# A change to a kernel

A Trainium2 kernel in raw Bass. Each change is traced through the code before it is run; then its result is given, and at the end why.

## The inputs

From the reference program:

~~~python
kernel_name = 'mk_gnn_resnorm_d1_gnn_r32_ce6c53'
~~~

The reference program's inputs, by name, type and shape:

~~~text
x: float32 [3125, 128]
src: int32 [53125]
dst: int32 [53125]
edge_attr_64: float32 [53125, 64]
L0_gnn_u: float32 [1, 4]
L0_gnn_W1: float32 [192, 128]
L0_gnn_b1: float32 [128]
L0_gnn_g1: float32 [128]
L0_gnn_be1: float32 [128]
L0_gnn_W2: float32 [256, 256]
L0_gnn_b2: float32 [256]
L0_gnn_g2: float32 [256]
L0_gnn_be2: float32 [256]
L0_gnn_Wl: float32 [256, 128]
L0_gnn_bl: float32 [128]
~~~

## The kernel

This version passes the check below. Parts that the changes do not touch are left out, as marked.

~~~python
from contextlib import ExitStack
import concourse.bass as bass
from concourse import mybir
F32 = mybir.dt.float32
BF16 = mybir.dt.bfloat16
I32 = mybir.dt.int32
ALU = mybir.AluOpType
ACT = mybir.ActivationFunctionType
AX_X = mybir.AxisListType.X
P = 128
EPS = 1e-5
TINY = 1e-20
TILES = 4
GROUP = TILES * P
U = 4
KEEP = 3
WIN = 64
BEYOND = 64
WIDE = 256
EARLY = 3
QUAD = 32
def gnn_kernel(nc, E, x, xt, src, dst, dst_rows, ea, W1, b1, g1, be1, W2, b2, g2, be2, Wl, bl, out):
    N, F = x.shape
    NI, FE = ea.shape[0], ea.shape[1] // 2
    H2 = W2.shape[1] // P
    NT = 25
    PN = N // NT
    NG = NI * U
    assert F == P and FE * 2 == P and NT * PN == N and H2 == 2
    assert (NG - 1) * GROUP < E <= NG * GROUP
    YROWS = 25 * P
    NB = (N + WIDE) // WIDE
    NAGG = NB * WIDE
    assert NAGG >= N + WIN and NI % 2 == 0
    CH = 4 * PN
    CHUNKS = [(c, min(CH, N - c)) for c in range(0, N, CH)]
    NC = len(CHUNKS)
    DVE_MEAN = 2
    DVE_RELU = 4
    DVE_NORM = [0, 0, 0, 0, 2, 2, 1]
    BATCH = [(t, min(4, NT - t)) for t in range(0, NT, 4)]
    XLOADS = [BATCH[0:1], BATCH[1:2], BATCH[2:4], BATCH[4:]]
    YSAVES = [BATCH[0:2], BATCH[2:4], BATCH[4:6], BATCH[6:]]
    ytab = nc.dram_tensor("ytab", (YROWS, F), F32, kind="Internal").ap()
    h2x_dram = nc.dram_tensor("h2x_dram", (P, H2, N), F32, kind="Internal").ap()
    spill = nc.dram_tensor("spill", (NI, P, TILES * F), F32, kind="Internal").ap()
    rc_dram = nc.dram_tensor("rc_dram", (N,), F32, kind="Internal").ap()
    hot_dram = nc.dram_tensor("hot_dram", (NI, P, U * TILES * WIN), BF16, kind="Internal").ap()
    ctx = ExitStack()
    with ctx:
        def sb(name, shape, dt=F32):
            return ctx.enter_context(nc.sbuf_tensor(name, shape, dt))
        def pb(name, shape):
            return ctx.enter_context(nc.psum_tensor(name, shape, F32))
        def sem(name):
            return ctx.enter_context(nc.semaphore(name))
        GF = TILES * F
        res = sb("res", [P, NI * KEEP * GF])
        work = sb("work", [P, 6, GF])
        away = [work[:, 0, :], work[:, 1, :]]
        folded = work[:, 3, 2 * F:3 * F]
        gdiag = work[:, 3, 3 * F:4 * F]
        mx = work[:, 0:4, :]
        onesf = work[:, 3, F:2 * F]
# ... lines 65 to 70 left out
        hot = [hotb, hotb1]
        hotb2 = work[:, 5, :].bitcast(BF16).rearrange("p (q w) -> p q w", q=U)
        agg = sb("agg", [P, NAGG])
        cnt = sb("cnt", [P, NAGG])
        srci = sb("srci", [P, TILES, NG], I32)
        loc = sb("loc", [P, TILES, NG])
# ... lines 77 to 80 left out
        iota = sb("iota", [P, WIN])
        ones = sb("ones", [P, 1])
        onesb = sb("onesb", [P, P], BF16)
        epsc = sb("epsc", [P, 1])
        col = sb("col", [P, 24])
        cntc = sb("cntc", [P, NT])
        rowc = sb("rowc", [1, 4])
        rowi = sb("rowi", [1, 4], I32)
        RCN = NI // 2 - 5
        XTP = NT // RCN
        RCP = 5
        RCW = N // RCP
        CUTS = [(0, PN // 16 * 16), (PN // 16 * 16, PN)]
        NODEIN = 16 * ((H2 + len(CUTS)) * (RCN + 1) + 3 + 3 * H2)
        TAB = 16 * (len(CUTS) * len(YSAVES) + 1)
# ... lines 96 to 99 left out
        at = NI * KEEP * GF
        def tail(n):
            nonlocal at
            at -= n
            return res[:, at:at + n]
# ... lines 105 to 117 left out
        def head(n):
            nonlocal near
            near += n
            return res[:, near - n:near]
# ... lines 122 to 139 left out
        XP = 10
        XW = XP * NT
        XN = PN // XP
        XLAST = (PN - XN * XP) * NT
        w2x = agg[:, 0:H2 * P]
        h2x = agg[:, 3 * GF:3 * GF + H2 * XW]
        xgt = [agg[:, (1 + k) * GF:(2 + k) * GF] for k in range(2)]
        assert H2 * XW <= 512 and XLAST and XN % 2 == 0 and XN + 1 <= (NI * KEEP * GF - N) // (KEEP * GF) - 1
        psT = [pb(f"psT{i}", [P, 512]) for i in range(2)]
        psH = [pb(f"psH{i}", [P, GF]) for i in range(2)]
        psC = [pb(f"psC{i}", [P, GF]) for i in range(2)]
        psS = pb("psS", [P, 512])
        psX = pb("psX", [P, 512])
        psA = [psH[0], psH[1], psC[0], psC[1]]
        psP = [psH[0], psH[1], psT[0], psC[1]]
        gram = psX[:, 0:F]
        negu = psX[:, 0:F].unsqueeze(1).broadcast_to([P, TILES, F])
        COLS = [(k, min(512, NAGG - k)) for k in range(0, NAGG, 512)]
        psK = [psT[1], psC[0], psH[0]]
        assert NG <= P and WIN * U <= 512
        BANK = [psT[0], psT[1], psS] + psA
# ... lines 161 to 182 left out
        prod_ready = sem("ea_product_ready")
# ... lines 184 to 186 left out
        xg_copied = sem("x_rows_copied")
        h_ready = sem("h_ready")
        h_summed = sem("h_summed")
        grammed = sem("gram_added")
        s_folded = sem("sums_folded")
        spilled = [sem(f"spilled{p}") for p in range(2)]
        hotb_ready = sem("hotb_ready")
        cnt_ps = sem("cnt_psum_ready")
# ... lines 195 to 199 left out
        s_bn1 = sem("bn1_chain")
# ... lines 201 to 205 left out
        hot_saved = [sem(f"hot_saved{p}") for p in range(2)]
# ... lines 207 to 223 left out
        agg_set = sem("agg_preset")
# ... lines 225 to 249 left out
        C_SUM, C_G, C_BE, C_B1, C_M, C_Q, C_V, C_SD, C_R, C_S, C_T, C_U, C_AG = range(13)
        k2 = col[:, 14:20]
        rootc = col[:, 22:23]
        def c(i, n=1):
            return col[:, i:i + n]
        def resg(i, q):
            return res[:, bass.ds((i * KEEP + q) * GF, GF)]
        def slot(i, par, q):
            return resg(i, q) if q < KEEP else away[par]
        def tiles(g):
            return g.rearrange("p (j f) -> p j f", j=TILES)
        def first(i, q, back_by):
            return isinstance(i, int) and U * i + q < back_by
        def normalise(act, b, zv, zov):
            t0, n = BATCH[b]
            act.wait_ge(s_ln, b + 1)
            for t in range(t0, t0 + n - DVE_NORM[b]):
                act.activation(zov[:, t, :], zv[:, t, :], ACT.Identity, bias=nm3[0:PN, t:t + 1],
                               scale=rs3[0:PN, t:t + 1]).then_inc(s_zo, 1)
        def counts_out(q):
            q.dma_start(cntc[0:PN, :], cnt[0:1, 0:N]).then_inc(s_cc, 16)
        def counts_to_dram(q):
            q.wait_ge(s_rc, 2)
            q.dma_start(rc_dram.rearrange("(p t) -> p t", t=NT), cntc[0:PN, :]).then_inc(s_rcd, 16)
        def counts_back(q, k):
            if k == 0:
                q.wait_ge(s_rcd, 16)
                q.wait_ge(agg_set, 2)
            cut = slice(k * RCW, (k + 1) * RCW)
            q.dma_start(cnt[:, cut], rc_dram[cut].partition_broadcast(P)).then_inc(s_rcb, 16)
        def invert_counts(dve):
            dve.wait_ge(s_cc, 16)
            dve.tensor_scalar(cntc[0:PN, :], cntc[0:PN, :], 1.0, None, ALU.max).then_inc(s_rc, 1)
            dve.wait_ge(s_rc, 1)
            dve.reciprocal(cntc[0:PN, :], cntc[0:PN, :]).then_inc(s_rc, 1)
# ... lines 285 to 330 left out
        def _(sp):
# ... lines 332 to 345 left out
            def load_ea(i, par):
                if not first(i, 0, 2 * U):
                    sp.wait_ge(prod_ready, U * (i - 1))
                sp.dma_start(eat[par], ea[bass.ds(i, 1), :, :].rearrange("i p e -> (i p) e")).then_inc(ea_loaded[par], 16)
            def spill_out(i, par):
                sp.wait_ge(h_ready, U * i + U)
                sp.dma_start(spill[bass.ds(i, 1), :, :].rearrange("a p f -> (a p) f"), away[par]).then_inc(spilled[par], 16)
# ... lines 353 to 375 left out
            def load_hot(i, par):
                sp.dma_start((hotb, hotb2)[par][:, :, :].rearrange("p q w -> p (q w)"),
                             hot_dram[bass.ds(i, 1), :, :].rearrange("a p w -> (a p) w")
                             ).then_inc(hot_back[par], 16)
            def load_back(i):
                sp.wait_ge(m_ready, U * i + 1)
                sp.sem_inc(slot_passed, 1)
                sp.wait_ge(reload, 16 * (i + 1))
                sp.sem_inc(slot_passed, 1)
                sp.dma_start(resg(i, 0), spill[bass.ds(i + 1, 1), :, :].rearrange("a p f -> (a p) f")
                             ).then_inc(reload, 16)
            h2v = h2.rearrange("p (h t c) -> p h t c", h=H2, t=NT)
            xnv2 = xn[0:PN, :].rearrange("p (t f) -> p t f", t=NT)
            def load_nodes(k, half):
                for h in range(H2 if half == 0 else 0):
                    sp.dma_start(h2v[:, h, bass.ds(k * XTP, XTP), :],
                                 h2x_dram[:, h, bass.ds(k * XTP * PN, XTP * PN)].rearrange("p (t c) -> p t c", c=PN)
                                 ).then_inc(s_nodein, 16)
                if half == 1:
                    for a, b in CUTS:
                        sp.dma_start(xnv2[a:b, bass.ds(k * XTP, XTP), :],
                                     x[bass.ds(k * XTP * PN, XTP * PN), :].rearrange("(t p) f -> p t f", p=PN)[a:b]
                                     ).then_inc(s_nodein, 16)
            def load_rest():
                for h in range(H2):
                    sp.dma_start(h2v[:, h, RCN * XTP:NT, :],
                                 h2x_dram[:, h, RCN * XTP * PN:N].rearrange("p (t c) -> p t c", c=PN)
                                 ).then_inc(s_nodein, 16)
                for a, b in CUTS:
                    sp.dma_start(xnv2[a:b, RCN * XTP:NT, :],
                                 x[RCN * XTP * PN:N, :].rearrange("(t p) f -> p t f", p=PN)[a:b]).then_inc(s_nodein, 16)
            def load_weights():
                sp.dma_start(w2, W2[F:2 * F, :]).then_inc(s_nodein, 16)
                sp.dma_start(wl.rearrange("p (k c) -> p k c", k=H2), Wl.rearrange("(k p) c -> p k c", k=H2)
                             ).then_inc(s_nodein, 16)
                sp.dma_start(blr[0:PN, :], bl.partition_broadcast(PN)).then_inc(s_nodein, 16)
            sp.wait_ge(spilled[0], 8 * NI)
            for p in range(2):
                sp.wait_ge(hot_saved[p], 8 * NI)
            sp.wait_ge(cnt_ps, NI - 1)
            load_hot(0, 0)
            sp.wait_ge(prod_ready, NG)
            sp.dma_start(back, spill[0, :, :]).then_inc(reload, 16)
            load_hot(1, 1)
            spill_out(NI - 1, 1)
            with sp.If(wide < WIN):
                load_back(0)
                sp.wait_ge(cnt_whole, len(COLS))
                counts_out(sp)
                def load_step(i, par):
                    sp.wait_ge(hotf_ready, U * (i - 1))
                    sp.sem_inc(slot_passed, 1)
                    load_hot(i, par)
                    load_back(i - 1)
# ... lines 430 to 463 left out
            for b, (t, n) in enumerate(BATCH):
# ... lines 465 to 468 left out
                for c0, c1 in CUTS:
                    sp.dma_start(ov[c0:c1, t:t + n, :], zov[c0:c1, t:t + n, :]).then_inc(s_out, 16)
            sp.wait_ge(s_out, 16 * len(CUTS) * len(BATCH))
        @block.gpsimd
        def _(pool):
# ... lines 474 to 485 left out
            def gather_x(q):
                rows = slot(0, 0, q)
                for j in range(TILES):
                    pool.indirect_dma_start(
                        rows[:, j * F:(j + 1) * F], None, x,
                        bass.IndirectOffsetOnAxis(ap=srci[:, j, q:q + 1], axis=0)
                    ).then_inc(x_gathered[q], 16)
            def gather(i, q):
                g = U * i + q
                if i >= 2:
                    pool.wait_ge(h_ready, g - 2 * U + 1)
                if q == KEEP and i >= 2:
                    pool.wait_ge(spilled[i % 2], 16 * (i // 2))
                    pool.wait_ge(grammed, g - 2 * U + 1)
                    pool.wait_ge(h_summed, g - 2 * U + 1)
                if (i + 1) * KEEP * GF > NI * KEEP * GF - N and q == 0:
                    pool.wait_ge(x_ps, XN + 1)
                rows = res[:, (i * KEEP + q) * GF:(i * KEEP + q + 1) * GF] if q < KEEP else away[i % 2]
                for j in range(TILES):
                    pool.indirect_dma_start(
                        rows[:, j * F:(j + 1) * F], None, ytab,
                        bass.IndirectOffsetOnAxis(ap=srci[:, j, g:g + 1], axis=0)
                    ).then_inc(gathered[i % 2][q], 16)
            pool.wait_ge(s_src, 16)
            for q in range(EARLY):
                if q == EARLY - 1:
                    pool.wait_ge(s_yps, len(BATCH))
                gather_x(q)
            pool.wait_ge(s_tab, TAB)
# ... lines 515 to 518 left out
            def add_window(i, q):
                g = U * i + q
                base = nc.values_load(basei[0:1, bass.ds(g, 1)], engines=(mybir.EngineType.Pool,), min_val=0,
                                      max_val=N, skip_runtime_bounds_check_because="dst holds node numbers")
                pool.wait_ge(wsum_ready, g + 1)
                if not first(i, q, 1):
                    pool.wait_ge(agg_added, g)
                w = agg[:, bass.ds(base, WIN)]
                pool.tensor_tensor(w, w, wsum[:, q, :], ALU.add).then_inc(agg_added, 1)
            pool.wait_ge(s_wide, 1)
            wide = pool.value_load(rowi[0:1, 0:1], min_val=0, max_val=N)
# ... lines 530 to 546 left out
        def _(pe):
            pe.wait_ge(s_ident, 1)
            def spread_bases():
                pe.wait_ge(s_rowf, 2)
                pe.matmul(psT[0][:, 0:NG], drowb[0:NG, :], ident[0:NG, 0:NG], start=True, stop=True)
                pe.transpose(psT[1][0:1, 0:NG], rowst[0:NG, 2:3], ident[0:NG, 0:NG]).then_inc(s_rowt, 1)
            xtv = xt0.rearrange("f (t p) -> f t p", t=NT)
            LISTS = len(BATCH) - 1
# ... lines 555 to 568 left out
            pe.wait_ge(s_wsgn, 2)
            def product(i, par, nth, q):
                g = U * i + q
                if q == 0:
                    pe.wait_ge(ea_loaded[par], 16 * nth)
                pe.wait_ge(h_ready, g - U + 1)
                for b in range(2):
                    last = pe.matmul(psP[q][:, b * 2 * F:(b + 1) * 2 * F], ea_cols(par, q, b),
                                     w1e[:, :, :].rearrange("p a f -> p (a f)"), start=True, stop=True)
                last.then_inc(prod_ready, 1)
            def ea_cols(par, q, b):
                at = (q * 2 + b) * P
                return eat[par][:, at:at + P]
            def gram_step(i, par, q):
                g = U * i + q
                last_one = isinstance(i, int) and g == NG - 1
                pe.wait_ge(h_ready, g + 1)
                for j in range(TILES):
                    h = slot(i, par, q)[:, j * F:(j + 1) * F]
                    ins = pe.matmul(gram, h, h, start=(first(i, q, 1) and j == 0), stop=(last_one and j == TILES - 1))
                    if last_one:
                        last = pe.matmul(psT[0][:, 0:1], h, ones[:, :], start=False, stop=(j == TILES - 1))
                ins.then_inc(grammed, 1)
                if last_one:
                    last.then_inc(s_folded, 1)
            def turn_first(q):
                if q < EARLY:
                    pe.wait_ge(x_gathered[q], 64)
                    if q >= 2:
                        pe.wait_ge(xg_copied, q - 1)
                    for j in range(TILES):
                        last = pe.transpose(psC[q % 2][:, j * P:(j + 1) * P], slot(0, 0, q)[:, j * F:(j + 1) * F],
                                            ident[:, :])
                    last.then_inc(xg_turned, 1)
            def product_first(q):
                if q == 0:
                    pe.wait_ge(ea_loaded[0], 16)
                    pe.wait_ge(s_ysb, len(BATCH))
                if q == 2:
                    pe.wait_ge(s_idx, 1)
# ... lines 609 to 611 left out
                if q < EARLY:
                    pe.wait_ge(xg_copied, q + 1)
                    for j in range(TILES):
                        last = pe.matmul(psP[q][:, j * F:(j + 1) * F], xgt[q % 2][:, j * P:(j + 1) * P], w1x[:, :],
                                         start=False, stop=(j == TILES - 1))
                last.then_inc(prod_ready, 1)
            def counts(i, par):
                pe.wait_ge(hotb_ready, U * (i + 1))
                if not (isinstance(i, int) and i == 0):
                    pe.wait_ge(cnt_placed, i)
                for j in range(TILES):
                    last = pe.matmul(psC[0][:, 0:U * WIN].rearrange("p (q w) -> p q w", q=U), onesb[:, :],
                                     hot[par][:, :, j * WIN:(j + 1) * WIN], start=(j == 0), stop=(j == TILES - 1))
                last.then_inc(cnt_ps, 1)
            def x_product(k, n):
                if not (isinstance(k, int) and k == 0):
                    pe.wait_ge(x_out, H2 * k)
                for h in range(H2):
                    last = pe.matmul(psT[1][:, h * XW:h * XW + n * NT].rearrange("o (p t) -> o p t", t=NT), w2x[:, h * P:(h + 1) * P],
                                     xtv[:, :, bass.ds(k * XP, n)].rearrange("f t p -> f p t"), start=True, stop=True)
                last.then_inc(x_ps, 1)
            def edge_step(i, par, nth):
                for q in range(U):
                    product(i, par, nth, q)
                    gram_step(i - 1, 1 - par, q)
                counts(i, par)
            turn_first(0)
            for q in range(U):
# ... lines 640 to 651 left out
            pe.wait_ge(x_out, H2 * (XN + 1))
            pe.wait_ge(h_ready, NG - U + 1)
            for n, (c0, cw) in enumerate(COLS):
                if n >= len(psK):
                    pe.wait_ge(cnt_whole, n - len(psK) + 1)
                pe.matmul(psK[n % len(psK)][:, 0:cw], onesf, cnt[:, c0:c0 + cw], start=True, stop=True
                          ).then_inc(cnt_summed, 1)
            for q in range(U - 1):
                gram_step(NI - 1, 1, q)
            pe.wait_ge(s_folded, 1)
            pe.matmul(psT[0][:, 0:1], folded, ones[:, :], start=True, stop=False)
            gram_step(NI - 1, 1, U - 1)
            pe.wait_ge(s_uin, 1)
            pe.matmul(psX[:, 0:F], onesf, work[:, 3, 0:F], start=True, stop=True).then_inc(s_ups, 1)
            pe.wait_ge(s_wide, 1)
            wide = pe.value_load(rowi[0:1, 0:1], min_val=0, max_val=N)
            def window_sum(i, q):
                g = U * i + q
                pe.wait_ge(m_ready, g + 1)
                pe.wait_ge(hotf_ready, g + 1)
                if not first(i, q, 4):
                    pe.wait_ge(wsum_ready, g - 3)
                for j in range(TILES):
                    n = min(WIN + BEYOND, (TILES - j) * WIN)
                    last = pe.matmul(psA[q][:, 0:n], mx[:, q, j * F:(j + 1) * F], hotf[:, q, j * WIN:j * WIN + n],
                                     start=(j == 0), stop=(j == TILES - 1))
                last.then_inc(summed, 1)
            pe.wait_ge(cnt_whole, len(COLS))
            with pe.If(wide < WIN):
                for q in range(U):
# ... lines 682 to 685 left out
            with pe.Else():
                pe.wait_ge(g_base, 1)
                pe.matmul(psT[0][:, 0:NG], work[0:1, 3, F:2 * F], work[0:1, 2, 0:NG], start=True,
                          stop=True).then_inc(g_base, 1)
                with pe.Fori(0, NG) as g:
                    with pe.Fori(0, NB) as b:
# ... lines 692 to 716 left out
            def bias(b):
                for t in range(BATCH[b][1]):
                    pe.matmul(BANK[b][0:PN, t * F:(t + 1) * F], ident[0:PN, 0:PN], blr[0:PN, :], start=(t == 0),
                              stop=False)
# ... lines 721 to 725 left out
            for b, (t0, n) in enumerate(BATCH):
                pe.wait_ge(s_h2r, b + 1 if b < DVE_RELU else H2 * (b + 1) - DVE_RELU)
                pe.wait_ge(s_h2rd, min(b + 1, DVE_RELU))
                for t in range(n):
# ... lines 730 to 738 left out
        def _(act):
# ... lines 740 to 744 left out
            for b, (t, n) in enumerate(BATCH):
                act.wait_ge(s_yps, b + 1)
                act.activation(ysb[0:PN, t * F:(t + n) * F], psH[b % 2][0:PN, 0:n * F], ACT.Copy).then_inc(s_ysb, 1)
            def x_rows_out(q):
                act.wait_ge(xg_turned, q + 1)
                if q >= 2:
                    act.wait_ge(prod_ready, q - 1)
                act.activation(xgt[q % 2], psC[q % 2][:, :], ACT.Copy).then_inc(xg_copied, 1)
            def hot_out(i, par):
                act.wait_ge(hotb_ready, U * i + U)
                act.dma_start(hot_dram[bass.ds(i, 1), :, :].rearrange("a p w -> (a p) w"),
                              hot[par][:, :, :].rearrange("p q w -> p (q w)")).then_inc(hot_saved[par], 16)
            def x_product_out(k, n):
                act.wait_ge(x_ps, k + 1)
                if not (isinstance(k, int) and k == 0):
                    act.wait_ge(x_saved, 16 * k)
                for h in range(H2):
                    act.activation(h2x[:, h * XW:h * XW + n * NT], psT[1][:, h * XW:h * XW + n * NT], ACT.Copy).then_inc(x_out, 1)
                act.wait_ge(x_out, H2 * (k + 1))
                act.dma_start(h2x_dram[:, :, bass.ds(k * XW, n * NT)],
                              h2x.rearrange("p (h c) -> p h c", h=H2)[:, :, 0:n * NT]).then_inc(x_saved, 16)
            def whole_counts(n):
                c0, cw = COLS[n]
                act.wait_ge(cnt_summed, n + 1)
                act.activation(cnt[:, c0:c0 + cw], psK[n % len(psK)][:, 0:cw], ACT.Copy).then_inc(cnt_whole, 1)
            for q in range(EARLY):
                x_rows_out(q)
            hot_out(0, 0)
            act.wait_ge(s_tab, TAB)
            act.wait_ge(s_idx, 1)
            x_product_out(0, XP)
            hot_out(1, 1)
            for i in range(2, NI):
                if i <= XN + 1:
                    x_product_out(i - 1, XP if i <= XN else PN - XN * XP)
                hot_out(i, i % 2)
            for n in range(len(COLS)):
                whole_counts(n)
            def mark_edgeless(half):
                if half == 0:
                    act.wait_ge(cnt_whole, len(COLS))
                    act.wait_ge(x_saved, 16 * (XN + 1))
                cut = slice(half * NAGG // 2, (half + 1) * NAGG // 2)
                act.activation(agg[:, cut], cnt[:, cut], ACT.Relu, bias=ones[:, :], scale=-1.0).then_inc(agg_set, 1)
            mark_edgeless(0)
            mark_edgeless(1)
            act.activation(rootc, epsc[:, :], ACT.Sqrt)
            act.wait_ge(s_bn1, 4)
            act.activation(c(C_SD), c(C_V), ACT.Sqrt, bias=epsc[:, :]).then_inc(s_sqrt1, 1)
            act.wait_ge(s_wide, 1)
            wide = act.value_load(rowi[0:1, 0:1], min_val=0, max_val=N)
            def hot_rows(i, q, par, uses):
                g = U * i + q
                if q == 0:
                    act.wait_ge(hot_back[par], 16 * uses)
                if not first(i, q, 4):
                    act.wait_ge(summed, g - 3)
                act.activation(hotf[:, q, :], (hotb, hotb2)[par][:, q, :], ACT.Copy).then_inc(hotf_ready, 1)
            def window_out(i, q):
                g = U * i + q
                act.wait_ge(summed, g + 1)
                if not first(i, q, 4):
                    act.wait_ge(agg_added, g - 3)
                act.activation(wsum[:, q, :], psA[q][:, 0:WIN], ACT.Copy).then_inc(wsum_ready, 1)
            def spread_step(i, par, uses):
                for q in range(U):
                    hot_rows(i, q, par, uses)
                    if q >= 2:
                        window_out(i, q - 2)
                    elif not (isinstance(i, int) and i == 0):
                        window_out(i - 1, q + 2)
            act.wait_ge(prod_ready, NG)
            with act.If(wide < WIN):
                for par in range(2):
# ... lines 819 to 839 left out
            def relu(n):
                c0, cw = CHUNKS[n]
                for h in range(H2 if n >= DVE_RELU else 1):
                    act.activation(h2r[:, h * N + c0:h * N + c0 + cw], h2[:, h * N + c0:h * N + c0 + cw], ACT.Relu,
                                   bias=colh[:, 12 + h:13 + h], scale=colh[:, 10 + h:11 + h]).then_inc(s_h2r, 1)
# ... lines 845 to 854 left out
        def _(dve):
            chain = [0]
            def link(ins):
                chain[0] += 1
                ins.then_inc(s_dv, 1)
                dve.wait_ge(s_dv, chain[0])
            dve.memset(w1e[:, :, :], 0.0).then_inc(s_w, 1)
# ... lines 862 to 864 left out
            link(dve.tensor_scalar(sgn, sgn, -1.0, None, ALU.add))
            dve.tensor_tensor(w1x[:, :], w1x[:, :], sgn, ALU.mult).then_inc(s_wsgn, 1)
            dve.wait_ge(s_rows, 32)
            link(dve.tensor_copy(drowf[0:NG, :], drow[0:NG, :].bitcast(I32)))
            dve.tensor_copy(loc[:, :, :].rearrange("p j g -> p (j g)"), dsti.bitcast(I32))
            dve.tensor_reduce(rowst[0:NG, 0:1], drowf[0:NG, :], AX_X, ALU.min)
            link(dve.tensor_reduce(rowst[0:NG, 1:2], drowf[0:NG, :], AX_X, ALU.max))
            dve.tensor_copy(drowb[0:NG, :], rowst[0:NG, 0:1].broadcast_to([NG, P])).then_inc(s_rowf, 1)
            dve.tensor_tensor(rowst[0:NG, 2:3], rowst[0:NG, 1:2], rowst[0:NG, 0:1], ALU.subtract).then_inc(s_rowf, 1)
            dve.wait_ge(s_cols, 16 * 6)
# ... lines 875 to 882 left out
            link(dve.reciprocal(c(C_T), c(C_AG)))
            link(dve.tensor_tensor(c(C_T), c(C_T), c(C_BE), ALU.mult))
            dve.memset(psS[:, :], 0.0)
            dve.wait_ge(s_rowt, 1)
            link(dve.tensor_tensor(loc[:, :, :], loc[:, :, :], psT[0][:, 0:NG].unsqueeze(1).broadcast_to([P, TILES, NG]),
                                   ALU.subtract))
            link(dve.tensor_reduce(rowc[0:1, 0:1], psT[1][0:1, 0:NG], AX_X, ALU.max))
# ... lines 890 to 894 left out
            link(dve.tensor_reduce(rowc[0:1, 1:2], highs[:, 0:NG - U], AX_X, ALU.max))
            link(dve.tensor_scalar(rowc[0:1, 1:2], rowc[0:1, 1:2], float(WIN), rowc[0:1, 0:1], ALU.add, ALU.max))
            dve.tensor_copy(rowi[0:1, 0:1], rowc[0:1, 1:2]).then_inc(s_wide, 1)
            def onehot_b(i, par, nth, q):
                g = U * i + q
                if q == 0 and not first(i, 0, 2 * U):
                    dve.wait_ge(cnt_ps, i - 1)
                    dve.wait_ge(hot_saved[par], 16 * (nth - 1))
                dve.tensor_tensor(hot[par][:, q, :].rearrange("p (j w) -> p j w", j=TILES),
                                  iota[:, :].unsqueeze(1).broadcast_to([P, TILES, WIN]),
                                  loc[:, :, bass.ds(g, 1)].broadcast_to([P, TILES, WIN]), ALU.is_equal).then_inc(hotb_ready, 1)
            def make_h(i, par, nth, q):
                g = U * i + q
                dve.wait_ge(prod_ready, g + 1)
                if isinstance(i, int) and i == 0 and q < EARLY:
                    dve.tensor_copy(slot(i, par, q), psP[q][:, :]).then_inc(h_ready, 1)
                    return
                dve.wait_ge(gathered[par][q], 64 * (nth - 1) if par == 0 and q < EARLY else 64 * nth)
                dve.tensor_tensor(slot(i, par, q), psP[q][:, :], slot(i, par, q), ALU.add).then_inc(h_ready, 1)
            def sum_h(i, par, q):
                g = U * i + q
                dve.wait_ge(h_ready, g + 1)
                if not first(i, q, 1):
                    dve.wait_ge(h_summed, g)
                dve.tensor_tensor(psS[:, :], slot(i, par, q), psS[:, :], ALU.add).then_inc(h_summed, 1)
            def place_counts(i):
                bases = [nc.values_load(basei[0:1, bass.ds(U * i + q, 1)], engines=(mybir.EngineType.DVE,),
                                        min_val=0, max_val=N,
                                        skip_runtime_bounds_check_because="dst holds node numbers") for q in range(U)]
                dve.wait_ge(cnt_ps, i + 1)
                if not (isinstance(i, int) and i == 0):
                    dve.wait_ge(cnt_placed, i)
                for q in range(U):
                    r = QUAD * q
                    last = dve.tensor_copy(cnt[r:r + 1, bass.ds(bases[q], WIN)],
                                           psC[0][r:r + 1, q * WIN:(q + 1) * WIN])
                last.then_inc(cnt_placed, 1)
            def edge_step(i, par, nth):
                for q in range(U):
                    make_h(i, par, nth, q)
                    if not (isinstance(i, int) and i == NI - 1):
                        onehot_b(i + 1, 1 - par, nth + par, q)
                    if isinstance(i, int) and U * i + q == NG - 1:
                        break
                    sum_h(i, par, q)
                    if q == (0 if isinstance(i, int) and i == NI - 1 else 1):
                        place_counts(i)
                    if isinstance(i, int) and i == NI - 1 and q == U - 2:
                        dve.wait_ge(h_summed, NG - 1)
                        dve.tensor_reduce(folded, psS[:, :].rearrange("p (j f) -> p f j", j=TILES), AX_X, ALU.add
                                          ).then_inc(s_folded, 1)
            dve.wait_ge(s_set, 1)
            dve.wait_ge(s_idx, 1)
            for q in range(U):
                onehot_b(0, 0, 1, q)
            edge_step(0, 0, 1)
            edge_step(1, 1, 1)
            for i in range(2, NI - 1):
                edge_step(i, i % 2, i // 2 + 1)
            edge_step(NI - 1, 1, NI // 2)
            def bn(ins):
                bnc[0] += 1
                ins.then_inc(s_bn1, 1)
                dve.wait_ge(s_bn1, bnc[0])
            bnc = [0]
            dve.wait_ge(grammed, NG)
            bn(dve.scalar_tensor_tensor(out=gdiag, in0=gram, scalar=1.0 / E, in1=ident[:, :], op0=ALU.mult,
                                        op1=ALU.mult))
            dve.wait_ge(s_folded, 2)
            dve.tensor_scalar(c(C_M), psT[0][:, 0:1], 1.0 / E, None, ALU.mult)
            bn(dve.tensor_reduce(c(C_Q), gdiag, AX_X, ALU.add))
            bn(dve.scalar_tensor_tensor(out=c(C_V), in0=c(C_M), scalar=c(C_M), in1=c(C_Q), op0=ALU.mult,
                                        op1=ALU.subtract))
            bn(dve.tensor_scalar(c(C_V), c(C_V), -1.0, 0.0, ALU.mult, ALU.max))
            bn(dve.tensor_tensor(c(C_M), c(C_M), c(C_B1), ALU.add))
            bn(dve.tensor_tensor(c(C_M), c(C_B1), c(C_M), ALU.subtract))
            dve.wait_ge(s_sqrt1, 1)
            bn(dve.scalar_tensor_tensor(out=c(C_U), in0=c(C_T), scalar=c(C_SD), in1=c(C_M), op0=ALU.mult,
                                        op1=ALU.add))
            dve.tensor_scalar(work[:, 3, 0:F], ident[:, :], c(C_U), -1.0, ALU.mult, ALU.mult).then_inc(s_uin, 1)
            bn(dve.reciprocal(c(C_R), c(C_SD)))
            bn(dve.tensor_tensor(c(C_S), c(C_R), c(C_AG), ALU.mult))
            dve.wait_ge(s_ups, 1)
            def maxes(i, q):
                g = U * i + q
                if not first(i, q, 4):
                    dve.wait_ge(summed, g - 3)
                if q < KEEP:
                    hin = resg(i, q)
                else:
                    dve.wait_ge(reload, 16 * (i + 1))
                    hin = back if isinstance(i, int) and i == 0 else resg(i - 1, 0)
                dve.tensor_tensor(tiles(mx[:, q, :]), tiles(hin), negu, ALU.max).then_inc(m_ready, 1)
            def sum_step(i):
                for q in range(U):
                    maxes(i, q)
# ... lines 991 to 1030 left out
            def b2n(ins):
                bn2[0] += 1
                ins.then_inc(s_bn2, 1)
                dve.wait_ge(s_bn2, bn2[0])
# ... lines 1035 to 1063 left out
            def out_relu(b):
                t0, n = BATCH[b]
                dve.wait_ge(s_ops, b + 1)
                dve.scalar_tensor_tensor(out=z[0:PN, t0 * F:(t0 + n) * F], in0=BANK[b][0:PN, 0:n * F], scalar=0.0,
                                         in1=xn[0:PN, t0 * F:(t0 + n) * F], op0=ALU.max, op1=ALU.add).then_inc(s_z, 1)
            def row_stats(b):
                t0, n = BATCH[b]
                dve.wait_ge(s_z, b + 1)
                for t in range(t0, t0 + n):
                    ins = dve.bn_stats(b3[:, t, :], zv[:, t, :])
                ins.then_inc(s_rst, 1)
            def join_stats(b):
                t0, n = BATCH[b]
                dve.wait_ge(s_rst, b + 1)
                for t in range(t0, t0 + n):
                    ins = dve.bn_aggr(m3[:, t, :], b3[:, t, :])
                ins.then_inc(s_rag, 1)
            def rstd(b):
                t0, n = BATCH[b]
                dve.wait_ge(s_sqrt3, b + 1)
                dve.reciprocal(rs3[0:PN, t0:t0 + n], rs3[0:PN, t0:t0 + n]).then_inc(s_rs, 1)
            def shift(b):
                t0, n = BATCH[b]
                dve.wait_ge(s_rs, b + 1)
                dve.scalar_tensor_tensor(out=nm3[0:PN, t0:t0 + n], in0=m3[:, t0:t0 + n, 0], scalar=-1.0,
                                         in1=rs3[0:PN, t0:t0 + n], op0=ALU.mult, op1=ALU.mult).then_inc(s_ln, 1)
            zov = zo[0:PN, :].rearrange("p (t f) -> p t f", t=NT)
            def normalise_last(b):
                t0, n = BATCH[b]
                dve.wait_ge(s_ln, b + 1)
                for t in range(t0 + n - DVE_NORM[b], t0 + n):
                    dve.tensor_scalar(zov[:, t, :], zv[:, t, :], rs3[0:PN, t:t + 1], nm3[0:PN, t:t + 1], ALU.mult,
                                      ALU.add).then_inc(s_zod, 1)
            NBT = len(BATCH)
# ... lines 1098 to 1106 left out
_INS = ['x', 'src', 'dst', 'edge_attr_64', 'L0_gnn_W1', 'L0_gnn_b1', 'L0_gnn_g1', 'L0_gnn_be1', 'L0_gnn_W2',
        'L0_gnn_b2', 'L0_gnn_g2', 'L0_gnn_be2', 'L0_gnn_Wl', 'L0_gnn_bl']
def kernel(**inputs):
# ... lines 1110 to 1116 left out
    N, F = x.shape
    E, FE = ea.shape
    NT = 25
    NG = -(-E // GROUP)
    def whole_groups(a, fill):
        return np.concatenate([a, np.full((NG * GROUP - E,) + a.shape[1:], fill, a.dtype)])
# ... lines 1123 to 1131 left out
    laid.update((name, given[name]) for name in _INS[4:])
    for name, a in laid.items():
        a = np.ascontiguousarray(a)
        arrays[f"in_{name}"] = a
        args.append(nc.dram_tensor(f"in_{name}", a.shape, mybir.dt.from_np(a.dtype), kind="ExternalInput").ap())
    shape = inputs['x'].shape
    args.append(nc.dram_tensor("out_dram", shape, F32, kind="ExternalOutput").ap())
# ... lines 1139 to 1142 left out
~~~

## The check

Each version is built for the chip and then run in the instruction-level simulator with its race detector on. The run must end, and the outputs must be finite and agree with the reference within bounds. A version can fail by a data race, a semaphore race, a deadlock, NaN or inf, wrong values, a read of memory that it has not written, or a refusal by the build. The simulator fills memory that was never written with NaN and refuses most reads of bytes that still belong to an earlier tile.

## Change 1, to the kernel above

~~~diff
--- before.py
+++ after.py
@@ -58,7 +58,7 @@
         res = sb("res", [P, NI * KEEP * GF])
         work = sb("work", [P, 6, GF])
         away = [work[:, 0, :], work[:, 1, :]]
-        folded = work[:, 3, 2 * F:3 * F]
+        folded = [work[:, 3, 2 * F:3 * F], work[:, 3, 3 * F:4 * F]]
         gdiag = work[:, 3, 3 * F:4 * F]
         mx = work[:, 0:4, :]
         onesf = work[:, 3, F:2 * F]
@@ -84,6 +84,7 @@
         epsc = sb("epsc", [P, 1])
         col = sb("col", [P, 24])
         cntc = sb("cntc", [P, NT])
+        hsum = sb("hsum", [P, 2, U * WIN], BF16)
         rowc = sb("rowc", [1, 4])
         rowi = sb("rowi", [1, 4], I32)
         RCN = NI // 2 - 5
@@ -144,6 +145,7 @@
         w2x = agg[:, 0:H2 * P]
         h2x = agg[:, 3 * GF:3 * GF + H2 * XW]
         xgt = [agg[:, (1 + k) * GF:(2 + k) * GF] for k in range(2)]
+        sq = [agg[:, (4 + k) * GF:(5 + k) * GF] for k in range(2)]
         assert H2 * XW <= 512 and XLAST and XN % 2 == 0 and XN + 1 <= (NI * KEEP * GF - N) // (KEEP * GF) - 1
         psT = [pb(f"psT{i}", [P, 512]) for i in range(2)]
         psH = [pb(f"psH{i}", [P, GF]) for i in range(2)]
@@ -152,7 +154,7 @@
         psX = pb("psX", [P, 512])
         psA = [psH[0], psH[1], psC[0], psC[1]]
         psP = [psH[0], psH[1], psT[0], psC[1]]
-        gram = psX[:, 0:F]
+        gram = psT[0][:, F:2 * F]
         negu = psX[:, 0:F].unsqueeze(1).broadcast_to([P, TILES, F])
         COLS = [(k, min(512, NAGG - k)) for k in range(0, NAGG, 512)]
         psK = [psT[1], psC[0], psH[0]]
@@ -187,7 +189,9 @@
         xg_copied = sem("x_rows_copied")
         h_ready = sem("h_ready")
         h_summed = sem("h_summed")
-        grammed = sem("gram_added")
+        sq_ready = sem("squares_ready")
+        sq_summed = sem("squares_summed")
+        hsum_ready = sem("hot_tiles_summed")
         s_folded = sem("sums_folded")
         spilled = [sem(f"spilled{p}") for p in range(2)]
         hotb_ready = sem("hotb_ready")
@@ -412,7 +416,7 @@
             sp.wait_ge(spilled[0], 8 * NI)
             for p in range(2):
                 sp.wait_ge(hot_saved[p], 8 * NI)
-            sp.wait_ge(cnt_ps, NI - 1)
+            sp.wait_ge(hsum_ready, NI)
             load_hot(0, 0)
             sp.wait_ge(prod_ready, NG)
             sp.dma_start(back, spill[0, :, :]).then_inc(reload, 16)
@@ -492,12 +496,11 @@
                     ).then_inc(x_gathered[q], 16)
             def gather(i, q):
                 g = U * i + q
-                if i >= 2:
-                    pool.wait_ge(h_ready, g - 2 * U + 1)
-                if q == KEEP and i >= 2:
+                if i >= 2 and q == 0:
+                    pool.wait_ge(h_ready, g - U)
+                if i >= 2 and q == KEEP:
                     pool.wait_ge(spilled[i % 2], 16 * (i // 2))
-                    pool.wait_ge(grammed, g - 2 * U + 1)
-                    pool.wait_ge(h_summed, g - 2 * U + 1)
+                    pool.wait_ge(h_ready, g - U - 1)
                 if (i + 1) * KEEP * GF > NI * KEEP * GF - N and q == 0:
                     pool.wait_ge(x_ps, XN + 1)
                 rows = res[:, (i * KEEP + q) * GF:(i * KEEP + q + 1) * GF] if q < KEEP else away[i % 2]
@@ -579,18 +582,6 @@
             def ea_cols(par, q, b):
                 at = (q * 2 + b) * P
                 return eat[par][:, at:at + P]
-            def gram_step(i, par, q):
-                g = U * i + q
-                last_one = isinstance(i, int) and g == NG - 1
-                pe.wait_ge(h_ready, g + 1)
-                for j in range(TILES):
-                    h = slot(i, par, q)[:, j * F:(j + 1) * F]
-                    ins = pe.matmul(gram, h, h, start=(first(i, q, 1) and j == 0), stop=(last_one and j == TILES - 1))
-                    if last_one:
-                        last = pe.matmul(psT[0][:, 0:1], h, ones[:, :], start=False, stop=(j == TILES - 1))
-                ins.then_inc(grammed, 1)
-                if last_one:
-                    last.then_inc(s_folded, 1)
             def turn_first(q):
                 if q < EARLY:
                     pe.wait_ge(x_gathered[q], 64)
@@ -616,13 +607,10 @@
                                          start=False, stop=(j == TILES - 1))
                 last.then_inc(prod_ready, 1)
             def counts(i, par):
-                pe.wait_ge(hotb_ready, U * (i + 1))
-                if not (isinstance(i, int) and i == 0):
+                pe.wait_ge(hsum_ready, i + 1)
+                if i:
                     pe.wait_ge(cnt_placed, i)
-                for j in range(TILES):
-                    last = pe.matmul(psC[0][:, 0:U * WIN].rearrange("p (q w) -> p q w", q=U), onesb[:, :],
-                                     hot[par][:, :, j * WIN:(j + 1) * WIN], start=(j == 0), stop=(j == TILES - 1))
-                last.then_inc(cnt_ps, 1)
+                pe.matmul(psC[0][:, 0:U * WIN], onesb[:, :], hsum[:, par, :], start=True, stop=True).then_inc(cnt_ps, 1)
             def x_product(k, n):
                 if not (isinstance(k, int) and k == 0):
                     pe.wait_ge(x_out, H2 * k)
@@ -633,7 +621,6 @@
             def edge_step(i, par, nth):
                 for q in range(U):
                     product(i, par, nth, q)
-                    gram_step(i - 1, 1 - par, q)
                 counts(i, par)
             turn_first(0)
             for q in range(U):
@@ -656,11 +643,15 @@
                     pe.wait_ge(cnt_whole, n - len(psK) + 1)
                 pe.matmul(psK[n % len(psK)][:, 0:cw], onesf, cnt[:, c0:c0 + cw], start=True, stop=True
                           ).then_inc(cnt_summed, 1)
-            for q in range(U - 1):
-                gram_step(NI - 1, 1, q)
-            pe.wait_ge(s_folded, 1)
-            pe.matmul(psT[0][:, 0:1], folded, ones[:, :], start=True, stop=False)
-            gram_step(NI - 1, 1, U - 1)
+            for k in range(2):
+                pe.wait_ge(s_folded, k + 1)
+                pe.matmul(psT[0][:, k:k + 1], folded[k], ones[:, :], start=(k == 0), stop=False)
+            pe.wait_ge(h_ready, NG)
+            for j in range(TILES):
+                h = away[1][:, j * F:(j + 1) * F]
+                pe.matmul(gram, h, h, start=False, stop=False)
+                last = pe.matmul(psT[0][:, 0:1], h, ones[:, :], start=False, stop=(j == TILES - 1))
+            last.then_inc(s_folded, 1)
             pe.wait_ge(s_uin, 1)
             pe.matmul(psX[:, 0:F], onesf, work[:, 3, 0:F], start=True, stop=True).then_inc(s_ups, 1)
             pe.wait_ge(s_wide, 1)
@@ -750,8 +741,12 @@
                 if q >= 2:
                     act.wait_ge(prod_ready, q - 1)
                 act.activation(xgt[q % 2], psC[q % 2][:, :], ACT.Copy).then_inc(xg_copied, 1)
+            def squares(i, q):
+                g = U * i + q
+                act.wait_ge(h_ready, g + 1)
+                act.activation(sq[g % 2], slot(i, i % 2, q), ACT.Square).then_inc(sq_ready, 1)
             def hot_out(i, par):
-                act.wait_ge(hotb_ready, U * i + U)
+                act.wait_ge(hotb_ready, i + 1)
                 act.dma_start(hot_dram[bass.ds(i, 1), :, :].rearrange("a p w -> (a p) w"),
                               hot[par][:, :, :].rearrange("p q w -> p (q w)")).then_inc(hot_saved[par], 16)
             def x_product_out(k, n):
@@ -767,29 +762,42 @@
                 c0, cw = COLS[n]
                 act.wait_ge(cnt_summed, n + 1)
                 act.activation(cnt[:, c0:c0 + cw], psK[n % len(psK)][:, 0:cw], ACT.Copy).then_inc(cnt_whole, 1)
-            for q in range(EARLY):
-                x_rows_out(q)
+            x_rows_out(0)
+            for q in range(U):
+                if q + 1 < EARLY:
+                    x_rows_out(q + 1)
+                squares(0, q)
             hot_out(0, 0)
             act.wait_ge(s_tab, TAB)
             act.wait_ge(s_idx, 1)
-            x_product_out(0, XP)
-            hot_out(1, 1)
-            for i in range(2, NI):
+            for i in range(1, NI - 1):
+                squares(i, 0)
+                hot_out(i, i % 2)
                 if i <= XN + 1:
                     x_product_out(i - 1, XP if i <= XN else PN - XN * XP)
-                hot_out(i, i % 2)
-            for n in range(len(COLS)):
+                for q in range(1, U):
+                    squares(i, q)
+            squares(NI - 1, 0)
+            hot_out(NI - 1, 1)
+            whole_counts(0)
+            squares(NI - 1, 1)
+            for n in range(1, 5):
+                whole_counts(n)
+            squares(NI - 1, 2)
+            for n in range(5, len(COLS)):
                 whole_counts(n)
             def mark_edgeless(half):
                 if half == 0:
                     act.wait_ge(cnt_whole, len(COLS))
                     act.wait_ge(x_saved, 16 * (XN + 1))
+                else:
+                    act.wait_ge(sq_summed, NG - 1)
                 cut = slice(half * NAGG // 2, (half + 1) * NAGG // 2)
                 act.activation(agg[:, cut], cnt[:, cut], ACT.Relu, bias=ones[:, :], scale=-1.0).then_inc(agg_set, 1)
             mark_edgeless(0)
             mark_edgeless(1)
             act.activation(rootc, epsc[:, :], ACT.Sqrt)
-            act.wait_ge(s_bn1, 4)
+            act.wait_ge(s_bn1, 5)
             act.activation(c(C_SD), c(C_V), ACT.Sqrt, bias=epsc[:, :]).then_inc(s_sqrt1, 1)
             act.wait_ge(s_wide, 1)
             wide = act.value_load(rowi[0:1, 0:1], min_val=0, max_val=N)
@@ -883,6 +891,7 @@
             link(dve.reciprocal(c(C_T), c(C_AG)))
             link(dve.tensor_tensor(c(C_T), c(C_T), c(C_BE), ALU.mult))
             dve.memset(psS[:, :], 0.0)
+            dve.memset(psX[:, :], 0.0)
             dve.wait_ge(s_rowt, 1)
             link(dve.tensor_tensor(loc[:, :, :], loc[:, :, :], psT[0][:, 0:NG].unsqueeze(1).broadcast_to([P, TILES, NG]),
                                    ALU.subtract))
@@ -895,28 +904,40 @@
             link(dve.tensor_reduce(rowc[0:1, 1:2], highs[:, 0:NG - U], AX_X, ALU.max))
             link(dve.tensor_scalar(rowc[0:1, 1:2], rowc[0:1, 1:2], float(WIN), rowc[0:1, 0:1], ALU.add, ALU.max))
             dve.tensor_copy(rowi[0:1, 0:1], rowc[0:1, 1:2]).then_inc(s_wide, 1)
-            def onehot_b(i, par, nth, q):
-                g = U * i + q
-                if q == 0 and not first(i, 0, 2 * U):
+            def onehots(i):
+                if i >= 2:
+                    dve.wait_ge(hot_saved[i % 2], 16 * (i // 2))
+                dve.tensor_tensor(hot[i % 2][:, :, :].rearrange("p q (j w) -> p q j w", j=TILES),
+                                  iota[:, :].unsqueeze(1).unsqueeze(1).broadcast_to([P, U, TILES, WIN]),
+                                  loc[:, :, U * i:U * (i + 1)].rearrange("p j q -> p q j").unsqueeze(3).broadcast_to(
+                                      [P, U, TILES, WIN]), ALU.is_equal).then_inc(hotb_ready, 1)
+            def sum_hot(i):
+                if i >= 2:
                     dve.wait_ge(cnt_ps, i - 1)
-                    dve.wait_ge(hot_saved[par], 16 * (nth - 1))
-                dve.tensor_tensor(hot[par][:, q, :].rearrange("p (j w) -> p j w", j=TILES),
-                                  iota[:, :].unsqueeze(1).broadcast_to([P, TILES, WIN]),
-                                  loc[:, :, bass.ds(g, 1)].broadcast_to([P, TILES, WIN]), ALU.is_equal).then_inc(hotb_ready, 1)
+                with nc.allow_low_precision(reason="sums of four ones at most, which bf16 holds exactly"):
+                    dve.tensor_reduce(hsum[:, i % 2, :].rearrange("p (q w) -> p q w", q=U),
+                                      hot[i % 2][:, :, :].rearrange("p q (j w) -> p q w j", j=TILES), AX_X, ALU.add
+                                      ).then_inc(hsum_ready, 1)
             def make_h(i, par, nth, q):
                 g = U * i + q
-                dve.wait_ge(prod_ready, g + 1)
-                if isinstance(i, int) and i == 0 and q < EARLY:
+                if i == 0:
+                    dve.wait_ge(prod_ready, g + 1)
+                elif q == 0:
+                    dve.wait_ge(prod_ready, g + U)
+                if i == 0 and q < EARLY:
                     dve.tensor_copy(slot(i, par, q), psP[q][:, :]).then_inc(h_ready, 1)
                     return
                 dve.wait_ge(gathered[par][q], 64 * (nth - 1) if par == 0 and q < EARLY else 64 * nth)
                 dve.tensor_tensor(slot(i, par, q), psP[q][:, :], slot(i, par, q), ALU.add).then_inc(h_ready, 1)
             def sum_h(i, par, q):
-                g = U * i + q
-                dve.wait_ge(h_ready, g + 1)
-                if not first(i, q, 1):
-                    dve.wait_ge(h_summed, g)
+                dve.wait_ge(h_ready, U * i + q + 1)
                 dve.tensor_tensor(psS[:, :], slot(i, par, q), psS[:, :], ALU.add).then_inc(h_summed, 1)
+            def sum_sq(g):
+                dve.wait_ge(sq_ready, g + 1)
+                dve.tensor_tensor(psX[:, :], sq[g % 2], psX[:, :], ALU.add).then_inc(sq_summed, 1)
+            def fold(k, ps):
+                dve.tensor_reduce(folded[k], ps[:, :].rearrange("p (j f) -> p f j", j=TILES), AX_X, ALU.add
+                                  ).then_inc(s_folded, 1)
             def place_counts(i):
                 bases = [nc.values_load(basei[0:1, bass.ds(U * i + q, 1)], engines=(mybir.EngineType.DVE,),
                                         min_val=0, max_val=N,
@@ -932,37 +953,48 @@
             def edge_step(i, par, nth):
                 for q in range(U):
                     make_h(i, par, nth, q)
-                    if not (isinstance(i, int) and i == NI - 1):
-                        onehot_b(i + 1, 1 - par, nth + par, q)
-                    if isinstance(i, int) and U * i + q == NG - 1:
-                        break
+                    if q == 0:
+                        onehots(i + 1)
                     sum_h(i, par, q)
-                    if q == (0 if isinstance(i, int) and i == NI - 1 else 1):
+                    if q == 1:
+                        sum_hot(i + 1)
+                    if U * i + q:
+                        sum_sq(U * i + q - 1)
+                    if q == 1:
                         place_counts(i)
-                    if isinstance(i, int) and i == NI - 1 and q == U - 2:
-                        dve.wait_ge(h_summed, NG - 1)
-                        dve.tensor_reduce(folded, psS[:, :].rearrange("p (j f) -> p f j", j=TILES), AX_X, ALU.add
-                                          ).then_inc(s_folded, 1)
+            def last_step(i, par, nth):
+                for q in range(U - 1):
+                    make_h(i, par, nth, q)
+                    sum_h(i, par, q)
+                    sum_sq(U * i + q - 1)
+                    if q == 0:
+                        place_counts(i)
+                dve.wait_ge(h_summed, NG - 1)
+                fold(0, psS)
+                sum_sq(NG - 2)
+                dve.wait_ge(sq_summed, NG - 1)
+                fold(1, psX)
+                make_h(i, par, nth, U - 1)
             dve.wait_ge(s_set, 1)
             dve.wait_ge(s_idx, 1)
-            for q in range(U):
-                onehot_b(0, 0, 1, q)
-            edge_step(0, 0, 1)
-            edge_step(1, 1, 1)
-            for i in range(2, NI - 1):
+            onehots(0)
+            dve.wait_ge(hotb_ready, 1)
+            sum_hot(0)
+            for i in range(NI - 1):
                 edge_step(i, i % 2, i // 2 + 1)
-            edge_step(NI - 1, 1, NI // 2)
+            last_step(NI - 1, 1, NI // 2)
             def bn(ins):
                 bnc[0] += 1
                 ins.then_inc(s_bn1, 1)
                 dve.wait_ge(s_bn1, bnc[0])
             bnc = [0]
-            dve.wait_ge(grammed, NG)
+            dve.wait_ge(s_folded, 3)
             bn(dve.scalar_tensor_tensor(out=gdiag, in0=gram, scalar=1.0 / E, in1=ident[:, :], op0=ALU.mult,
                                         op1=ALU.mult))
-            dve.wait_ge(s_folded, 2)
             dve.tensor_scalar(c(C_M), psT[0][:, 0:1], 1.0 / E, None, ALU.mult)
             bn(dve.tensor_reduce(c(C_Q), gdiag, AX_X, ALU.add))
+            bn(dve.scalar_tensor_tensor(out=c(C_Q), in0=psT[0][:, 1:2], scalar=1.0 / E, in1=c(C_Q), op0=ALU.mult,
+                                        op1=ALU.add))
             bn(dve.scalar_tensor_tensor(out=c(C_V), in0=c(C_M), scalar=c(C_M), in1=c(C_Q), op0=ALU.mult,
                                         op1=ALU.subtract))
             bn(dve.tensor_scalar(c(C_V), c(C_V), -1.0, 0.0, ALU.mult, ALU.max))
~~~

### Trace

1. The hunks, in order.
 - `folded` becomes a pair of slices of `work[:, 3]`; the second is the same bytes as `gdiag`.
 - `hsum` is new bf16 SBUF. `sq` is two GF slices of `agg`. `gram` moves from psX to psT[0] columns F:2F.
 - Semaphore `grammed` goes; `sq_ready`, `sq_summed` and `hsum_ready` come.
 - SP waits `hsum_ready` instead of `cnt_ps`. The Pool gather waits change.
 - PE loses `gram_step`; `counts` becomes one matmul on `hsum`; the tail of the statistics changes.
 - ACT gains `squares`, with `whole_counts` interleaved. `mark_edgeless(1)` waits `sq_summed`, and the `s_bn1` wait becomes 5.
 - DVE gains the psX memset, `onehots`, `sum_hot`, `sum_sq`, `fold` and `last_step`, drops `h_summed` in `sum_h`, and changes the `bn` chain.

2. `sq` space. It covers agg columns 2048 to 3072. `h2x` starts at 1536 and is 2·10·25 = 500 wide, ending at 2036; `xgt` is 512 to 1536. Does the edgeless preset overwrite squares still in use? Half 1 begins at NAGG/2, below 2048, and waits `sq_summed >= NG - 1`. Half 0 ends below 2048, since NAGG is at most 3328 with PN at most 128. Closed.

3. `sq` reuse. `squares` writes `sq[g % 2]` after `h_ready >= g+1`. The earlier reader is `sum_sq(g-2)`, issued in DVE step g-1, ahead of `make_h(g)`. The skill's PSUM page calls VectorE's queue strict FIFO, so the increment of `make_h(g)` comes after that read. Closed. No wait on `sq_summed` is needed there.

4. Pool. For i = 2, q = 3, g = 11, the wait is `h_ready >= 6`, the end of `make_h(1,1)`. The old readers of `away[0]` are `sum_h(0,3)`, `squares(0,3)` and the spill. `sum_sq(3)` waits `sq_ready >= 4` and sits in step (1,0), before `make_h(1,1)`; the spill has its own wait. For q = 0, `h_ready >= 4` means that every wait on `gathered[0]` from trip 0 has passed, so no increment can meet the wrong wait. Closed.

5. One-hots. `onehots(i+1)` is at q = 0 and `sum_hot(i+1)` at q = 1, with no `hotb_ready` wait between them. Is that read after write ordered? `sum_h(i,1)` waits `h_ready >= U*i + 2`, incremented by `make_h(i,1)`, which is issued after `onehots(i+1)`. The first trip has `dve.wait_ge(hotb_ready, 1)`. Reuse of `hot` waits `hot_saved`; reuse of `hsum` waits `cnt_ps >= i - 1`, where i is the index passed. The sums are at most four, exact in bf16, and `allow_low_precision` is given. The operands have three free dims. Closed.

6. `sum_h` without `h_summed`: for g = 5, `sum_h(4)` is followed by `make_h(5)` and the wait `h_ready >= 6`. That increment belongs to a later DVE instruction, so psS is complete. The same argument serves `sum_sq(g-1)` in `edge_step`: a `make_h` and its waited increment lie between two accumulations into psX.

7. Statistics. PE waits `s_folded` 1, then 2. The `start=True` matmul at column 0 clears the bank's bits; column 1 and `gram` then overwrite, and the later `start=False` matmuls add. psT[0]'s reader `make_h(NI-1, 2)` precedes `fold(0)`. `gdiag` overwrites `folded[1]` only after `s_folded >= 3`, which follows the PE read. The variance increment is now the fifth: gdiag, reduce, the added column, C_V, clamp. The ACT wait of 5 agrees.

8. Deadlock at the end. ACT issues `squares(NI-1,0)`, `whole_counts(0)`, `squares(NI-1,1)`, `whole_counts(1..4)`, `squares(NI-1,2)`. PE's column sums need `h_ready >= NG-U+1` and placed counts; `place_counts(NI-1)` is at q = 0, before `sum_sq(NG-4)`. PE reaches `s_folded` only after all column sums. No cycle is seen. In the middle trips, `x_product_out(i-1)` now precedes `squares(i,1)`; where PE issues `x_product` is left out, so that point rests unjudged.

9. `last_step` by hand. The end of the loop, q = 2, issues `make_h(NG-2)`, `sum_h(NG-2)`, `sum_sq(NG-3)`. Then come `dve.wait_ge(h_summed, NG - 1)`, `fold(0, psS)`, `sum_sq(NG - 2)`, `dve.wait_ge(sq_summed, NG - 1)`, `fold(1, psX)`.
 Is the psX result of `sum_sq(NG-3)` complete before `sum_sq(NG-2)` reads it? `h_summed >= NG-1` is met by `sum_h(NG-2)`, which was issued before `sum_sq(NG-3)`, so it says nothing of it. `fold(0)` increments `s_folded`, which DVE does not wait on here. `sum_sq(NG-2)` waits `sq_ready >= NG-1`, from `squares(NI-1,2)`; that waits `h_ready >= NG-1`, from `make_h(NG-2)`, again issued earlier. The `whole_counts` before it lead to PE and placed counts, not to `sum_sq(NG-3)`.

10. So the argument of step 6 does not extend here: no `make_h` stands between these two accumulations. Both read and write all of psX on DVE, and no semaphore wait proves the first complete. The skill's VectorE page states that the DRAIN does not make a same-engine read after write safe without a semaphore; it also measured that one intervening DVE op, here `fold(0)`, removes the stale read on silicon. A detector that goes by semaphores has no such allowance. The neighbouring code waits for its own results even across an intervening op: `h_summed` is awaited before `fold(0)` though `sum_sq(NG-3)` lies between.

11. Remaining places. SP reloads `hotb` after `hsum_ready >= NI` and `hot_saved`, which covers both readers. psX is memset before the loop and a later `link` covers it. psX is rewritten by the `negu` matmul only after `s_uin`, well past `fold(1)`. Operands are legal: one PSUM input per DVE instruction.

12. Weighing. The values, the semaphore counts and the reuse of `sq`, `hot` and `away` hold. The one access left open is the psX read in `sum_sq(NG-2)` after the psX write in `sum_sq(NG-3)`, unordered by any wait on every schedule. The forecast is a data race on psX in `last_step`. The doubt is whether the detector lets `fold(0)` between them count as order.

Verdict before the run: it fails with a data race (chance of passing: 42 in 100).

### Result

The version failed with a data race.

~~~text
RaceCondition: Single-core race (core 0)
READ(psX) without proper synchronization with prior op WRITE(psX) which is DVE instruction #496, but this READ is only synchronized with DVE instructions through #495.
Prior Instruction I-5368 : DVE TensorTensor wait:S[squares_ready]>=102 out=[dt.float32@psX_set:[[512, 128], [1, 512]]] in=[dt.float32@agg_set+2560:[[3328, 128], [1, 512]], dt.float32@psX_set:[[512, 128], [1, 512]]] op=AluOpType.add  update:S[squares_summed]++1
Current Instruction I-5372 : DVE TensorTensor wait:S[squares_ready]>=103 out=[dt.float32@psX_set:[[512, 128], [1, 512]]] in=[dt.float32@agg_set+2048:[[3328, 128], [1, 512]], dt.float32@psX_set:[[512, 128], [1, 512]]] op=AluOpType.add  update:S[squares_summed]++1
~~~

## Trying a fix

Steps 9 and 10 found this fault. I-5368, waiting `squares_ready` >= 102, is `sum_sq(NG - 3)`, with NG = 104; I-5372, waiting 103, is `sum_sq(NG - 2)`. The write of `psX` is #496, synchronization reaches only #495. A wait for `sq_summed >= NG - 2` supplies the missing order.

~~~diff
--- before.py
+++ after.py
@@ -972,4 +972,5 @@
                 dve.wait_ge(h_summed, NG - 1)
                 fold(0, psS)
+                dve.wait_ge(sq_summed, NG - 2)
                 sum_sq(NG - 2)
                 dve.wait_ge(sq_summed, NG - 1)
~~~

`sum_sq(g)` raises `sq_summed` to g + 1, so the count NG - 2 is reached exactly when `sum_sq(NG - 3)` completes. That instruction is already issued, so the wait cannot deadlock. Elsewhere a waited `make_h` separates the accumulations. The remaining risk is a fault that the stop hid: the bank shared by `gram` and the two sums, the fifth `s_bn1` increment, or a left-out user of the second `folded` slice. The order traced there holds, so a pass is likely. Chance of passing: 83 in 100.

The patched version passed the check.

The run confirms that one wait closes this race and that no second fault lay behind it in the simulator; the patched version was not run on a chip. The patch cures the fault for the check with a real order. It gives up only the freedom to issue `sum_sq(NG - 2)` before `sum_sq(NG - 3)` is known complete.

## Why change 1 failed

Between dependent DVE instructions the check wants an awaited increment from the earlier one or from a later DVE compute instruction, or an explicit drain. The message shows this, and the Trainium skill's VectorE page agrees that DRAIN does not make such a read safe. That page also measured that one intervening DVE op removes the stale read; `fold(0, psS)` is one. Before the change, psX held the PE's `gram`, without this DVE accumulation.

On a chip. Only the checker objects to this; by the code and the pages no harm to the result on a chip follows (not run).

The trace in hindsight. Steps 9 and 10 decided it, and they hold: the tail of `last_step` has no wait that proves the earlier addition complete. The result settles the doubt of steps 10 and 12: the checker does not take the intervening `fold(0)` as order. Step 8 left one point on unprinted lines, the place where PE issues `x_product`; the patched version passed the simulator, so no deadlock showed there.

To carry over. When waits on a same-engine accumulator are left out because another waited instruction always lies between two additions, check each peeled trip, where that instruction may be missing. There, find an explicit drain, or a wait that is met only once the earlier addition, or a compute instruction behind it on the same engine, has completed; the wait may reach it through other engines.
